# A change to a kernel

A Trainium2 kernel in raw Bass. Each change is traced through the code before it is run; then its result is given, and at the end why.

## The inputs

From the reference program:

~~~python
kernel_name = 'mk_cond_resid_d1_seqx_r2_8d1098'
_drawn_inputs = setup_inputs
def setup_inputs(seed: int=0):
    np.random.seed(seed)
    _w = jnp.asarray
    def _rec_inputs():
        import jax
        import jax.numpy as jnp
        _rk = jax.random.key(seed)
        x = -0.0003929 + 0.9999 * jax.random.normal(jax.random.fold_in(_rk, 1), (64, 128, 2048), jnp.float32)
        _lenS = 128 - jax.random.randint(jax.random.fold_in(_rk, 7), (64,), 0, max(1, 128 // 4) + 1, jnp.int32)
        _lenS2 = 128 - jax.random.randint(jax.random.fold_in(_rk, 8), (64,), 0, max(1, 128 // 4) + 1, jnp.int32)
        itok_B_8_3872 = jax.random.randint(jax.random.fold_in(_rk, 11), (64,), 8, 3873, jnp.int32)
        return (x, itok_B_8_3872)
    x, itok_B_8_3872 = _rec_inputs()
    def _L0_cond_setup():
        import math
        import jax, jax.numpy as jnp
        import numpy as np
        H, N, B, L = (128, 64, 16, 2048)
        DT_MIN, DT_MAX = (0.001, 0.1)
        def _get_kernel(log_dt, C, log_A_real, A_imag, length):
            Cc = C[..., 0] + 1j * C[..., 1]
            dt = jnp.exp(log_dt)
            A = -jnp.exp(log_A_real) + 1j * A_imag
            dtA = A * dt[:, None]
            P = dtA[:, :, None] * jnp.arange(length, dtype=jnp.float32)
            Cs = Cc * (jnp.exp(dtA) - 1.0) / A
            K = 2.0 * jnp.einsum('hn,hnl->hl', Cs, jnp.exp(P)).real
            return K
        key = jax.random.key(seed)
        ks = jax.random.split(key, 6)
        u = jax.random.normal(ks[0], (B, H, L), dtype=jnp.float32)
        length = jax.random.randint(ks[1], (B,), 0, L)
        log_dt = jax.random.uniform(ks[2], (H,), dtype=jnp.float32) * (math.log(DT_MAX) - math.log(DT_MIN)) + math.log(DT_MIN)
        C = jax.random.normal(ks[3], (H, N, 2), dtype=jnp.float32)
        log_A_real = jnp.log(0.5 * jnp.ones((H, N), dtype=jnp.float32))
        A_imag = math.pi * jnp.broadcast_to(jnp.arange(N, dtype=jnp.float32), (H, N))
        D = jax.random.normal(ks[4], (H,), dtype=jnp.float32)
        return {'u': u, 'length': length, 'log_dt': log_dt, 'C': C, 'log_A_real': log_A_real, 'A_imag': A_imag, 'D': D}
    _L0_cond_all = _L0_cond_setup()
    _L0_cond_in = {k: v for k, v in _L0_cond_all.items() if k in ('log_dt', 'C', 'log_A_real', 'A_imag', 'D')}
    del _L0_cond_all
    return {'x': x, 'itok_B_8_3872': itok_B_8_3872, 'L0_cond_log_dt': _L0_cond_in['log_dt'], 'L0_cond_C': _L0_cond_in['C'], 'L0_cond_log_A_real': _L0_cond_in['log_A_real'], 'L0_cond_A_imag': _L0_cond_in['A_imag'], 'L0_cond_D': _L0_cond_in['D']}
def setup_inputs(seed=0):
    import zlib
    import numpy as np
    out = dict(_drawn_inputs(seed))
    spreads = {'L0_cond_log_A_real': (-0.6931471824645996, 0.2)}
    factors = {}
    for name, (base, spread) in spreads.items():
        noise = np.random.default_rng([zlib.crc32(name.encode()), seed]).standard_normal(out[name].shape)
        drawn = base * np.exp(spread * noise) if base else spread * noise
        out[name] = jnp.asarray(drawn.astype(out[name].dtype))
    for name, factor in factors.items():
        out[name] = (out[name] * factor).astype(out[name].dtype)
    return out
~~~

## The kernel

This version passes the check below. Parts that the changes do not touch are left out, as marked.

~~~python
import math
from contextlib import ExitStack
import concourse.bass as bass
from concourse import mybir
ALU = mybir.AluOpType
ACT = mybir.ActivationFunctionType
F32 = mybir.dt.float32
F32R = mybir.dt.float32r
I32 = mybir.dt.int32
B, H, L, N = 64, 128, 2048, 64
P = 128
BLK = 128
CHUNK = 2 * BLK
HALF = L // 2
CPH = HALF // CHUNK
NC = 2 * CPH
SQ = 16
SLOTS = 6
GROUPS = H // SLOTS
KROW = 384
PAD = BLK - 1
POWERS = [2 ** k for k in range(11)]
NPOW = len(POWERS)
R_POW = POWERS.index(CHUNK)
A_POW = POWERS.index(SQ)
EVERY = (NC - 1) * B
LAST = [slice(0, 512), slice(512, 768), slice(768, HALF)]
STRIDE = 4
NEXP = len(POWERS[::STRIDE])
BANKS = 5
STEPS = [("R", 0), ("R", 1),
         ("B1", 12), ("B2", 12), ("X1", 12), ("Y1", 12),
         ("B1", 8), ("B2", 8), ("X1", 8), ("Y1", 8), ("X2", 8), ("Y2", 8),
         ("Y1", 0), ("Y1", 4), ("Y2", 0),
         ("B1", 0), ("B1", 4), ("B2", 0), ("B2", 4),
         ("X1", 0), ("X1", 4), ("X2", 0)]
SWAPPED = ("X2", "Y2")
EARLY = 8
T_K = len(STEPS)
K_GROUPS = [range(0, 1), range(1, 5), range(5, 9), range(9, 13), range(13, 16)]
SIGN = {("R", 1): 1, "Y1": 0, "Y2": 1, "B2": 1}
BY_VECTOR = [STEPS.index(k) for k in [("B1", 4), ("B2", 4), ("X1", 4)]]
WARM, WARM_Y, WARM_B = 12, 16, 8
ROUND = 1.5 * 2.0 ** 23
def s4d_kernel(nc, x, length, log_dt, C, log_A_real, A_imag, D, out):
    ctx = ExitStack()
    with ctx:
        def sb(name, shape, dt=F32):
            return ctx.enter_context(nc.sbuf_tensor(name, shape, dt))
        def sem(name):
            return ctx.enter_context(nc.semaphore(name))
        krows = nc.dram_tensor("krows", [H, KROW], F32)
        prm = sb("prm", [P, 1 + N])
        cin = sb("cin", [P, 2 * N])
        aim = sb("aim", [P, N])
        dvec = sb("dvec", [P, SQ])
        pw = sb("pw", [P, NPOW])
        rnd = sb("rnd", [P, 2])
        ilen = sb("ilen", [P, 1], I32)
        flen = sb("flen", [P, 1])
        ex0 = sb("ex0", [P, 1 + N])
        wide = sb("wide", [P, 3 * NPOW * N])
        em1 = sb("em1", [P, N])
        small = sb("small", [P, 7, N])
        lre_flat = sb("lre", [P, NPOW * N])
        lim_flat = sb("lim", [P, NPOW * N])
        NXY = sb("NXY", [P, SQ, 2, 3, N])
        mag_flat = sb("mag", [P, NPOW * N])
        NR = sb("NR", [P, 2, 3, 2, N])
        sgn = sb("sgn", [P, 2])
        ksb = sb("ksb", [P, SQ, P])
        ident = sb("ident", [P, P])
        W1 = sb("W1", [P, 2, H, SQ])
        W2 = sb("W2", [P, 2, H, SQ])
        B1 = sb("B1", [P, H, SQ])
        B2 = sb("B2", [P, H, SQ])
        q1 = sb("q1", [P, NPOW * N])
        q2 = sb("q2", [P, NPOW * N])
        q3 = sb("q3", [P, NPOW * N])
        q4 = sb("q4", [P, NPOW * N])
        RV = sb("RV", [P, 8, H])
# ... lines 82 to 92 left out
        zhi = [sb(f"zhi{i}", [P, NC * B], F32R) for i in range(2)]
        zlo = [sb(f"zlo{i}", [P, NC * B], F32R) for i in range(2)]
        ehi = [sb(f"ehi{i}", [P, P], F32R) for i in range(2)]
        elo = [sb(f"elo{i}", [P, P], F32R) for i in range(2)]
        eod = [sb(f"eod{i}", [P, P]) for i in range(2)]
        tw1, tw2 = (room[:, i].rearrange("p (a b c) -> p a b c", a=2, b=SQ) for i in (5, 6))
        pf = [sb("pf0", [P, 2, CHUNK]), room[:, 7].rearrange("p (a q) -> p a q", a=2)]
        fhi = [sb(f"fhi{i}", [P, CHUNK], F32R) for i in range(2)]
        flo = [sb(f"flo{i}", [P, CHUNK], F32R) for i in range(2)]
        traw = [sb(f"traw{i}", [P, CHUNK]) for i in range(2)]
        thi = [sb(f"thi{i}", [P, CHUNK], F32R) for i in range(2)]
        tlo = [sb(f"tlo{i}", [P, CHUNK], F32R) for i in range(2)]
        npn = NPOW * N
        def view(t, a=0):
            return t[:, a:a + npn].rearrange("p (k n) -> p k n", n=N)
        arg = view(q4)
        lre = view(lre_flat[:])
        NB = room[:].rearrange("p s t -> p (s t)").rearrange("p (i c n) -> p i c n", i=SQ, n=N)
        mag = view(mag_flat[:])
        sn, sh = (view(ksb[:].rearrange("p g t -> p (g t)"), q * npn) for q in range(2))
        cs = view(wide, npn)
        bsel = NXY[:].rearrange("p i t c n -> p (i t c n)")[:, 0:H * SQ].rearrange("p (h i) -> p h i", i=SQ)
        nb_temps = [xall[:, 4 + q // 2, q % 2 * (HALF // 2):(q % 2 + 1) * (HALF // 2)] for q in range(4)]
        ang, lim = view(wide), view(lim_flat[:])
        whole = wide[:, 2 * npn:3 * npn]
        def bank(name):
            return ctx.enter_context(nc.psum_tensor(name, [P, 512], F32))
        xt = [bank("xt_even"), bank("xt_odd")]
        vb = [bank(f"v{i}") for i in range(2)]
        yb = [[bank(f"y{i}{k}") for k in range(2)] for i in range(2)]
        pro = [vb[0], vb[1], yb[0][0], yb[0][1], yb[1][0]]
        k_banks = [yb[0][1], yb[0][0], yb[1][0], yb[0][0], yb[1][0]]
        b0 = yb[1][1][:, CHUNK:CHUNK + 2 * SQ].rearrange("p (w b) -> p w b", w=2)
        turns = yb[1][1][:, 0:2 * 4 * N].rearrange("p (c k n) -> p c k n", c=2, n=N)
        l1r, norm, g_re, g_im, t1, t2, t3 = (small[:, i, :] for i in range(7))
        ar, ai = ex0[:, 1:1 + N], aim[:]
        s_prm = sem("s_prm")
        s_ca = sem("s_ca")
        s_len = sem("s_len")
        s_round = sem("s_round")
        s_rounded = sem("s_rounded")
        s_pool0 = sem("s_pool0")
        s_dve = sem("s_dve")
        s_gp = sem("s_gp")
        s_arg = sem("s_arg")
        s_ang = sem("s_ang")
        s_sin = sem("s_sin")
        s_lam = sem("s_lam")
        s_ex0 = sem("s_ex0")
        s_norm = sem("s_norm")
        s_g = sem("s_g")
        s_nb = sem("s_nb")
        s_nxy = sem("s_nxy")
        s_turns = sem("s_turns")
        s_xdup = sem("s_xdup")
        s_xydup = sem("s_xydup")
        s_blate = sem("s_blate")
        s_bdup = sem("s_bdup")
        s_fill = [sem(f"s_fill{b}") for b in range(BANKS)]
        s_free = [sem(f"s_free{b}") for b in range(BANKS)]
        s_rot = sem("s_rot")
        s_kfill = sem("s_kfill")
        s_khalf = sem("s_khalf")
        s_bsel = sem("s_bsel")
        s_ksb = sem("s_ksb")
        s_kfin = sem("s_kfin")
        s_b0 = sem("s_b0")
        s_pf0 = sem("s_pf0")
        s_mask = sem("s_mask")
        s_xini = sem("s_xini")
        s_gpa = sem("s_gpa")
        s_swap = sem("s_swap")
        s_pe = sem("s_pe")
        s_yini = sem("s_yini")
        s_kz0 = sem("s_kz0")
        s_angles = sem("s_angles")
        s_whole = sem("s_whole")
        s_d = sem("s_d")
        s_kd_next = sem("s_kd_next")
        s_kz = sem("s_kz")
        s_kd_first = sem("s_kd_first")
        s_kd_eight = sem("s_kd_eight")
        s_kd_rest = sem("s_kd_rest")
        s_x = [sem(f"s_x{i}") for i in range(SLOTS)]
        s_out = [sem(f"s_out{i}") for i in range(SLOTS)]
        s_t = [sem(f"s_t{i}") for i in range(2)]
        s_tr = sem("s_tr")
        s_et = sem("s_et")
        s_in = sem("s_in")
        s_turn1 = sem("s_turn1")
        s_mid1 = sem("s_mid1")
        s_pairs = sem("s_pairs")
        s_turn2 = sem("s_turn2")
        s_mid2 = sem("s_mid2")
        s_fours = sem("s_fours")
        s_mid3 = sem("s_mid3")
        s_evens = sem("s_evens")
        s_turn4 = sem("s_turn4")
        s_mid4 = sem("s_mid4")
        s_states = sem("s_states")
        s_intra = sem("s_intra")
        s_y = sem("s_y")
        s_uhi = sem("s_uhi")
        s_ulo = sem("s_ulo")
# ... lines 197 to 207 left out
        s_pf = sem("s_pf")
        x_v = x.rearrange("b h (m f t) -> h f b m t", f=2, t=CHUNK)
        o_v = out.rearrange("b h (m f t) -> h f b m t", f=2, t=CHUNK)
        def groups(eng, body):
            for j in range(SLOTS):
                body(0, j)
            for j in range(SLOTS):
                body(1, j)
            with eng.Fori(2, GROUPS - 1) as g:
                for j in range(SLOTS):
                    body(g, j)
            for h in range((GROUPS - 1) * SLOTS, H):
                body(h // SLOTS, h % SLOTS)
        def e_bank(j):
            return yb[(j + 1) % 2][1][:, 0:2 * P]
        def on(g, j, d):
            return g + (j + d) // SLOTS, (j + d) % SLOTS
        def chan(g, j):
            return g * SLOTS + j
        def chunks(t):
            return t[:, 0:NC * B].rearrange("p (c b) -> p c b", b=B)
        def exists(g, j, d):
            return not isinstance(g, int) or 0 <= chan(g, j) + d < H
        def level(eng, link, table, turn, temps, k):
            m = 2 ** k
            old, new = slice(SQ - m, SQ), slice(SQ - 2 * m, SQ - m)
            re, im, re_new, im_new = table(old, 0), table(old, 1), table(new, 0), table(new, 1)
            rest = list(re.shape)[2:]
            if len(rest) == 2:
                c, s = (t.unsqueeze(1).unsqueeze(1).broadcast_to([P, m] + rest) for t in turn)
                rc, is_, rs, ic = (t[:, 0:2 * m * N].rearrange("p (m a n) -> p m a n", m=m, a=2) for t in temps)
            else:
                c, s = (t.unsqueeze(1).broadcast_to([P, m] + rest) for t in turn)
                rc, is_, rs, ic = (t[:, 0:m * N].rearrange("p (m n) -> p m n", m=m) for t in temps)
            eng.tensor_tensor(rc, re, c, ALU.mult)
# ... lines 243 to 247 left out
        def filled(eng, t):
            eng.wait_ge(s_fill[t % BANKS], t // BANKS + 1)
        def four(t):
            name, i = STEPS[t]
            if name == "R":
                return pro[t % BANKS][:, 0:3 * H].rearrange("p (k h) -> p k h", h=H)
            if name in SWAPPED:
                return pro[t % BANKS][:, 0:EARLY * SQ // 2].rearrange("p (h i) -> p h i", h=EARLY)
            return pro[t % BANKS][:].rearrange("p (h i) -> p h i", i=4)
        def place(t):
            name, i = STEPS[t]
            if name == "R":
                return RV[:, i:6:2, :]
            if name in SWAPPED:
                return W2[:, SWAPPED.index(name), 0:EARLY, i:i + SQ // 2]
            return {"B1": B1[:], "B2": B2[:], "X1": W1[:, 0], "Y1": W1[:, 1]}[name][:, :, i:i + 4]
        def sign(t):
            column = SIGN.get(STEPS[t], SIGN.get(STEPS[t][0]))
            return None if column is None else sgn[:, column:column + 1]
        def tables_placed(eng):
            for t in range(T_K - BANKS, T_K):
                eng.wait_ge(s_free[t % BANKS], t // BANKS + 1)
        def store_last(eng, cols, f):
            j = (H - 1) % SLOTS
            m = slice(cols.start // CHUNK, cols.stop // CHUNK)
            eng.dma_start(o_v[H - 1, f, :, m],
                          xs[j][f * B:(f + 1) * B, :].rearrange("p (m t) -> p m t", t=CHUNK)[:, m]).then_inc(s_out[j], 16)
        def k_part(k):
            g = K_GROUPS[k]
            return ksb[:, g[0]:g[-1] + 1, :], k_banks[k][:, 0:len(g) * P].rearrange("p (g t) -> p g t", t=P)
        block = ctx.enter_context(nc.Block())
        @block.sync
        def _(sp):
            sp.dma_start(prm[:, 0:1], log_dt.rearrange("(h a) -> h a", a=1)).then_inc(s_prm, 16)
            sp.dma_start(prm[:, 1:1 + N], log_A_real).then_inc(s_prm, 16)
            sp.dma_start(cin[:], C.rearrange("h n c -> h (n c)")).then_inc(s_ca, 16)
            sp.dma_start(aim[:], A_imag).then_inc(s_ca, 16)
            for f in range(2):
                sp.dma_start(ilen[f * B:(f + 1) * B, :], length.rearrange("(b a) -> b a", a=1)).then_inc(s_len, 16)
            def load_x(g, j):
                for f in range(2):
                    sp.dma_start(xs[j][f * B:(f + 1) * B, :].rearrange("p (m t) -> p m t", t=CHUNK),
                                 x_v[chan(g, j), f]).then_inc(s_x[j], 16)
            def store(g, j):
                for f in range(2):
                    sp.dma_start(o_v[chan(g, j), f],
                                 xs[j][f * B:(f + 1) * B, :].rearrange("p (m t) -> p m t", t=CHUNK)
                                 ).then_inc(s_out[j], 16)
            def load_t(g, j):
                src = bass.AP(krows.ap().tensor, chan(g, j) * KROW, [[1, P], [1, CHUNK]])
                sp.dma_start(traw[j % 2][:], src).then_inc(s_t[j % 2], 16)
            def store_k(c, g, done):
                dst = bass.AP(krows.ap().tensor, (8 * g[0] + c) * KROW, [[SQ, SQ], [8 * KROW, len(g)], [1, SQ]])
                sp.dma_start(dst, ksb[c * SQ:(c + 1) * SQ, g[0]:g[-1] + 1, c * SQ:(c + 1) * SQ]).then_inc(done, 16)
            def swap(w, half):
                to, by = (slice(half * N, half * N + N) for half in (half, 1 - half))
                sp.dma_start(W2[to, w, EARLY:, :], W1[by, w, EARLY:, :]).then_inc(s_swap, 16)
            for j in range(4):
                load_x(0, j)
            sp.wait_ge(s_pool0, 1)
            sp.dma_start(dvec[SQ - 1:P:SQ, :], D.rearrange("(g c) -> c g", c=8),
                         allow_slow_non_contiguous=True).then_inc(s_d, 16)
            sp.dma_start(krows.ap()[:, CHUNK:CHUNK + PAD], zpad[:]).then_inc(s_kz, 16)
            sp.wait_ge(s_nb, 3)
            for j in range(4, SLOTS):
                load_x(0, j)
            sp.wait_ge(s_kfin, 1)
            for c in range(2):
                store_k(c, range(0, 1), s_kd_first)
            sp.wait_ge(s_kz, 16)
            sp.wait_ge(s_kd_first, 16 * 2)
            for j in range(2):
                load_t(0, j)
            tables_placed(sp)
            sp.dma_start(bsel[0:N], B1[0:N]).then_inc(s_bsel, 16)
            sp.dma_start(bsel[N:P], B2[N:P]).then_inc(s_bsel, 16)
            for c in range(2, 8):
                store_k(c, range(0, 1), s_kd_eight)
            sp.wait_ge(s_kd_eight, 16 * 6)
            def slot(g, j):
                h = chan(g, j)
                start = isinstance(g, int) and g == 0
                early = isinstance(g, int) and g < 2
                if exists(g, j, 3) and not (start and j + 3 < SLOTS):
                    if exists(g, j, -3):
                        sp.wait_ge(s_out[(j + 3) % SLOTS], 32 * on(g, j, 3)[0])
                    load_x(*on(g, j, 3))
                if early and 2 <= h <= 5:
                    sp.wait_ge(s_kfin, 2)
                    for c in range(2 * h - 4, 2 * h - 2):
                        store_k(c, range(1, 5), s_kd_next)
                if early and h == 6:
                    sp.wait_ge(s_kd_next, 16 * 8)
                if early and 6 <= h <= 9:
                    sp.wait_ge(s_kfin, 3)
# ... lines 343 to 363 left out
        def _(pool):
            done = [0]
            def link(ins):
                done[0] += 1
                ins.then_inc(s_gp, 1)
                pool.wait_ge(s_gp, done[0])
            link(pool.memset(zpad[:], 0.0))
            link(pool.memset(ident[:], 0.0))
            link(pool.affine_select(out=ident[:], in_=ident[:], compare_op=ALU.not_equal, fill=1.0, base=0,
                                    pattern=[[-1, P]], channel_multiplier=1))
            link(pool.iota(mask[0:B, :], pattern=[[2 * CHUNK, CPH], [1, CHUNK]], base=0, channel_multiplier=0))
            link(pool.iota(mask[B:P, :], pattern=[[2 * CHUNK, CPH], [1, CHUNK]], base=CHUNK, channel_multiplier=0))
            pool.memset(sgn[0:N, 0:1], 1.0)
            pool.memset(sgn[N:P, 0:1], -1.0)
# ... lines 378 to 409 left out
            def b_table(i, c):
                return NB[:, i, 1 + c, :]
            link(level(pool, link, b_table, fine[0], nb_temps, 0))
            for k in range(1, 4):
                level(pool, link, b_table, fine[k], nb_temps, k).then_inc(s_nb, 1)
                pool.wait_ge(s_nb, k)
            late = slice(0, SQ // 2)
            pool.tensor_copy(NB[:, late, 3, :], NB[:, late, 2, :]).then_inc(s_blate, 1)
            pool.wait_ge(s_nxy, 4)
            pool.tensor_copy(NXY[:, late, 0, 2, :], NXY[:, late, 0, 0, :]).then_inc(s_xdup, 1)
            for n in range(2):
                part = mask[:, n * 512:(n + 1) * 512]
                pool.tensor_scalar(part, part, flen[:, 0:1], None, ALU.is_lt).then_inc(s_mask, 1)
            tables_placed(pool)
            def f_low(g, j):
                pool.wait_ge(s_fhi, chan(g, j) + 1)
                if exists(g, j, -2):
                    pool.wait_ge(s_y, 2 * chan(g, j) - 2)
                pool.tensor_tensor(flo[j % 2][:], pf[j % 2][:, 1, ::-1], fhi[j % 2][:].bitcast(F32),
                                   ALU.subtract).then_inc(s_flo, 1)
            def t_low(g, j):
                pool.wait_ge(s_thi, chan(g, j) + 1)
                pool.tensor_tensor(tlo[j % 2][:], traw[j % 2][:, ::-1], thi[j % 2][:].bitcast(F32),
                                   ALU.subtract).then_inc(s_tlo, 1)
            def channel(g, j):
                h, k = chan(g, j), j % 2
                w1 = W1[:, :, h, :].unsqueeze(3).broadcast_to([P, 2, SQ, SQ])
                w2 = W2[:, :, h, :].unsqueeze(3).broadcast_to([P, 2, SQ, SQ])
                b1 = B1[:, h, :].unsqueeze(1).unsqueeze(1).broadcast_to([P, 2, SQ, SQ])
                b2 = B2[:, h, :].unsqueeze(1).unsqueeze(1).broadcast_to([P, 2, SQ, SQ])
                if exists(g, j, -2):
                    pool.wait_ge(s_pf, h - 1)
# ... lines 442 to 462 left out
        def _(act):
            def copy(dst, src):
                return act.activation(dst, src, ACT.Copy)
            def x_high(g, j):
                act.wait_ge(s_tr, 2 * chan(g, j) + 1)
                copy(uhi[j % 3][:], xt[0][:]).then_inc(s_uhi, 1)
            def x_odd(g, j):
                act.wait_ge(s_tr, 2 * chan(g, j) + 2)
                copy(uod[j % 3][:], xt[1][:]).then_inc(s_uod, 1)
            act.wait_ge(s_arg, 1)
            for k in range(1, NEXP):
                act.activation(arg[:, k, :], arg[:, 0, :], ACT.Copy, scale=float(POWERS[STRIDE * k])).then_inc(s_arg, 1)
            act.wait_ge(s_pool0, 1)
            act.wait_ge(s_round, 1)
            act.activation(whole[:, 0:NEXP * N], q2[:, 0:NEXP * N], ACT.Identity, bias=rnd[:, 0:1],
                           scale=1.0 / math.log(2.0)).then_inc(s_rounded, 1)
            act.wait_ge(s_rounded, 1)
# ... lines 480 to 485 left out
            act.wait_ge(s_whole, 1)
            act.activation(q1[:], q1[:], ACT.Identity, bias=rnd[:, 1:2]).then_inc(s_whole, 1)
            act.wait_ge(s_ang, 1)
            sn_flat, sh_flat = (t.rearrange("p k n -> p (k n)") for t in (sn, sh))
            act.activation(sh_flat, flat, ACT.Sin, scale=0.5).then_inc(s_sin, 1)
            act.activation(sn_flat, flat, ACT.Sin).then_inc(s_sin, 1)
            act.wait_ge(s_sin, 1)
            act.activation(sh_flat, sh_flat, ACT.Square, scale=math.sqrt(2.0)).then_inc(s_sin, 1)
            act.wait_ge(s_sin, 3)
            act.activation(cs.rearrange("p k n -> p (k n)"), sh_flat, ACT.Identity, bias=pw[:, 0:1],
                           scale=-1.0).then_inc(s_sin, 1)
            act.wait_ge(s_lam, 1)
            copy(NXY[:, SQ - 1, 0, 0, :], lre[:, 0, :])
            copy(NXY[:, SQ - 1, 0, 1, :], lim[:, 0, :]).then_inc(s_xini, 1)
            act.wait_ge(s_lam, 2)
            copy(turns[:, 0], lre[:, A_POW:A_POW + 4, :])
            copy(turns[:, 1], lim[:, A_POW:A_POW + 4, :]).then_inc(s_turns, 1)
            act.wait_ge(s_lam, 3)
            for c, part in enumerate((lre, lim)):
                copy(NR[:, c], part[:, R_POW:, :].unsqueeze(2).broadcast_to([P, 3, 2, N])).then_inc(s_rot, 1)
            act.wait_ge(s_pool0, 1)
            def take(first, last):
                for t in range(STEPS.index(first), STEPS.index(last) + 1):
                    if t not in BY_VECTOR:
                        filled(act, t)
                        if sign(t) is None:
                            copy(place(t), four(t)).then_inc(s_free[t % BANKS], 1)
                        else:
                            act.activation(place(t), four(t), ACT.Copy, scale=sign(t)).then_inc(s_free[t % BANKS], 1)
            def double_b(i):
                copy(NB[:, i, 0::3, :], NB[:, i, 1:3, :]).then_inc(s_bdup, 1)
            def double_xy(i, table):
                copy(NXY[:, i, table, 2, :], NXY[:, i, table, 0, :]).then_inc(s_xydup, 1)
            take(("R", 0), ("R", 1))
            act.wait_ge(s_nb, 1)
            double_b(slice(12, 16))
            take(("B1", 12), ("B2", 12))
            take(("X1", 12), ("Y1", 12))
            act.wait_ge(s_nb, 2)
            double_b(slice(8, 12))
            act.wait_ge(s_nxy, 2)
            double_xy(slice(8, 16), slice(0, 2))
            take(("B1", 8), ("Y2", 8))
            act.wait_ge(s_nxy, 3)
            double_xy(slice(0, SQ // 2), 1)
            take(("Y1", 0), ("Y2", 0))
            act.wait_ge(s_nb, 3)
            copy(NB[:, 0:SQ // 2, 0, :], NB[:, 0:SQ // 2, 1, :]).then_inc(s_bdup, 1)
            take(("B1", 0), ("B2", 4))
            for t in range(STEPS.index(("B1", 0)), STEPS.index(("B2", 4)) + 1):
                act.wait_ge(s_free[t % BANKS], t // BANKS + 1)
            act.wait_ge(s_nxy, 4)
            copy(b0[:, 0], B1[:, 0, :])
            copy(b0[:, 1], B2[:, 0, :]).then_inc(s_b0, 1)
            take(("X1", 0), ("X2", 0))
            act.wait_ge(s_kfill, 1)
            act.wait_ge(s_d, 17)
            k_all, k_bank = k_part(0)
            copy(k_all, k_bank).then_inc(s_kz0, 1)
            act.wait_ge(s_kz0, 1)
            at_zero = [t.rearrange("p g (c i) -> p g c i", i=SQ)[:, 0, :, SQ - 1] for t in (k_all, k_bank)]
            act.activation(at_zero[0], at_zero[1], ACT.Identity, bias=dvec[:, 0:1]).then_inc(s_kfin, 1)
            def k_copy(k):
                act.wait_ge(s_kfill, k + 1)
                copy(*k_part(k)).then_inc(s_ksb, 1)
            def e_high(g, j):
                act.wait_ge(s_et, chan(g, j) + 1)
                copy(ehi[j % 2][:], e_bank(j)[:, 0:P]).then_inc(s_ehi, 1)
            def e_odd(g, j):
                copy(eod[j % 2][:], e_bank(j)[:, P:2 * P]).then_inc(s_eod, 1)
            def f_high(g, j):
                if exists(g, j, -1):
                    act.wait_ge(s_pf, chan(g, j))
                else:
                    act.wait_ge(s_pf0, 2)
                if exists(g, j, -2):
                    act.wait_ge(s_y, 2 * chan(g, j) - 2)
                copy(fhi[j % 2][:], pf[j % 2][:, 1, ::-1]).then_inc(s_fhi, 1)
            def t_high(g, j):
                act.wait_ge(s_t[j % 2], 16 * (chan(g, 0) // 2 + j // 2 + 1))
                copy(thi[j % 2][:], traw[j % 2][:, ::-1]).then_inc(s_thi, 1)
            def turned_halves(dst, src):
                copy(dst[0:N], src[N:P])
                return copy(dst[N:P], src[0:N])
            def turn_odds(g, j):
                act.wait_ge(s_in, chan(g, j) + 1)
                turned_halves(turned[j % 2][:, 0:3], chunks(vb[j % 2])[:, 1:6:2]).then_inc(s_turn1, 1)
            def turn_pairs(g, j):
                act.wait_ge(s_pairs, chan(g, j) + 1)
                turned_halves(turned[j % 2][:, 3:5], chunks(vb[j % 2])[:, 2:5:2]).then_inc(s_turn2, 1)
            def turn_evens(g, j):
                act.wait_ge(s_evens, chan(g, j) + 1)
                turned_halves(turned[j % 2][:, 0:3], chunks(vb[j % 2])[:, 2:7:2]).then_inc(s_turn4, 1)
            def z_high(g, j):
                act.wait_ge(s_states, chan(g, j) + 1)
                copy(zhi[j % 2][:, B:], vb[j % 2][:, B:NC * B]).then_inc(s_zhi, 1)
            def slot(g, j):
                here, one, two = (g, j), on(g, j, 1), on(g, j, 2)
# ... lines 584 to 624 left out
        def _(dve):
            done = [0]
            def link(ins):
                done[0] += 1
                ins.then_inc(s_dve, 1)
                dve.wait_ge(s_dve, done[0])
            def less(dst, src, high):
                return dve.tensor_tensor(dst, src, high.bitcast(F32), ALU.subtract)
            def x_low(g, j):
                dve.wait_ge(s_uhi, chan(g, j) + 1)
                return less(ulo[j % 3][:], xt[0][:], uhi[j % 3][:]).then_inc(s_ulo, 1)
# ... lines 636 to 638 left out
            def reduced(step, k, r, src):
                if step == 0:
                    return dve.tensor_scalar(r, src, -87.0, 87.0, ALU.max, ALU.min)
                if step == 1:
                    return dve.tensor_scalar(k, r, LOG2E, ROUND, ALU.mult, ALU.add)
                if step == 2:
                    return dve.tensor_scalar(k, k, ROUND, None, ALU.subtract)
                part = LN2A if step == 3 else LN2B
                return dve.scalar_tensor_tensor(out=r, in0=k, scalar=-part, in1=r, op0=ALU.mult, op1=ALU.add)
            def series(q, k, r, two_k):
                dve.tensor_scalar(two_k.bitcast(I32), k, 127.0, float(2 ** 23), ALU.add, ALU.mult)
                link(dve.tensor_scalar(q, r, 1.0 / math.factorial(7), None, ALU.mult))
                for d in range(6, 0, -1):
                    link(dve.scalar_tensor_tensor(out=q, in0=q, scalar=1.0 / math.factorial(d), in1=r,
                                                  op0=ALU.add, op1=ALU.mult))
            def times_two_k(dst, q, two_k):
                return dve.scalar_tensor_tensor(out=dst, in0=q, scalar=1.0, in1=two_k, op0=ALU.add, op1=ALU.mult)
            dve.wait_ge(s_prm, 16 * 2)
            k, r, q = whole[:, 0:1 + N], q2[:, 0:1 + N], q3[:, 0:1 + N]
            for step in range(5):
                link(reduced(step, k, r, prm[:]))
# ... lines 660 to 666 left out
            n = NEXP * N
            k, r, q, src = whole[:, 0:n], q2[:, 0:n], q3[:, 0:n], arg[:, 0:NEXP, :].rearrange("p k n -> p (k n)")
            dve.wait_ge(s_arg, NEXP)
            reduced(0, k, r, src).then_inc(s_round, 1)
# ... lines 671 to 707 left out
            def powers(lo, hi, parts):
                for to, by in parts:
                    ins = dve.tensor_tensor(to[:, lo:hi], mag[:, lo:hi], by[:, lo:hi], ALU.mult)
                ins.then_inc(s_lam, 1)
# ... lines 712 to 718 left out
            link(ins)
            dve.tensor_tensor(NXY[:, SQ - 1, 1, 0, :], t2, t1, ALU.add)
            dve.tensor_tensor(NXY[:, SQ - 1, 1, 1, :], t3, em1[:], ALU.subtract).then_inc(s_yini, 1)
            dve.wait_ge(s_turns, 1)
            temps = [xt[0], q2, xt[1], q4]
            coarse = [(turns[:, 0, k], turns[:, 1, k]) for k in range(4)]
            def both(i, c):
                return NXY[:, i, :, c, :]
            def y_table(i, c):
                return NXY[:, i, 1, c, :]
            def x_table(i, c):
                return NXY[:, i, 0, c, :]
            dve.wait_ge(s_xini, 1)
            dve.wait_ge(s_yini, 1)
            link(level(dve, link, both, coarse[0], temps, 0))
            powers(R_POW, NPOW, [(lim, sn), (lre, cs)])
            level(dve, link, both, coarse[1], temps, 1).then_inc(s_nxy, 1)
            dve.wait_ge(s_nxy, 1)
            level(dve, link, both, coarse[2], temps, 2).then_inc(s_nxy, 1)
            dve.wait_ge(s_nxy, 2)
            level(dve, link, y_table, coarse[3], temps, 3).then_inc(s_nxy, 1)
            dve.wait_ge(s_nxy, 3)
            level(dve, link, x_table, coarse[3], temps, 3).then_inc(s_nxy, 1)
            for k in range(2):
                dve.memset(zhi[k][:, 0:B].bitcast(F32), 0.0)
                dve.memset(zlo[k][:, 0:B].bitcast(F32), 0.0)
            for t in BY_VECTOR:
                filled(dve, t)
                if sign(t) is None:
                    dve.tensor_copy(place(t), four(t)).then_inc(s_free[t % BANKS], 1)
                else:
                    dve.tensor_scalar(place(t), four(t), sign(t), None, ALU.mult).then_inc(s_free[t % BANKS], 1)
            def add_d(g):
                k0 = ksb[:, g, :].rearrange("p g (c i) -> p g c i", i=SQ)[:, :, :, SQ - 1]
                d0 = dvec[:, g].unsqueeze(2).broadcast_to([P, g.stop - g.start, 8])
                dve.wait_ge(s_d, 17)
                dve.tensor_tensor(k0, k0, d0, ALU.add).then_inc(s_kfin, 1)
            square = [P, SQ, SQ]
            def first_table(n):
                w1, w2 = (w[:, n, 0, :].unsqueeze(2).broadcast_to(square) for w in (W1, W2))
                b1, b2 = (b0[:, w].unsqueeze(1).broadcast_to(square) for w in range(2))
                prod1, prod2 = (t[:, n * CHUNK:(n + 1) * CHUNK] for t in (yb[0][0], q2))
                dve.tensor_tensor(prod1.rearrange("p (b c) -> p b c", b=SQ), w1, b1, ALU.mult)
                link(dve.tensor_tensor(prod2.rearrange("p (b c) -> p b c", b=SQ), w2, b2, ALU.mult))
                dve.tensor_tensor(pf[0][:, n], prod1, prod2, ALU.subtract if n else ALU.add).then_inc(s_pf0, 1)
            def e_low(g, j):
                dve.wait_ge(s_eod, chan(g, j) + 1)
                less(elo[j % 2][:], e_bank(j)[:, 0:P], ehi[j % 2][:]).then_inc(s_elo, 1)
            def choose(g, j, part):
                a = part * 512
                dve.memset(tick[:, part:part + 1], 0.0)
                dve.copy_predicated(xs[j][:, a:a + 512], mask[:, a:a + 512], yb[j % 2][part][:]).then_inc(s_pred, 1)
            def choose_last(n, cols):
                j = (H - 1) % SLOTS
                src = (yb[j % 2][0][:], yb[j % 2][1][:, 0:CHUNK], vb[(j + 1) % 2][:, 0:CHUNK])[n]
                dve.memset(tick[:, 2 + n:3 + n], 0.0)
                dve.copy_predicated(xs[j][:, cols], mask[:, cols], src).then_inc(s_pred, 1)
            def times(out, src, h, k, other):
                return dve.scalar_tensor_tensor(out=out, in0=src, scalar=RV[:, k:k + 1, h], in1=other,
                                                op0=ALU.mult, op1=ALU.add)
            def pairs(g, j):
                h, z, m, w = chan(g, j), chunks(vb[j % 2]), mid[j % 2], turned[j % 2]
                dve.wait_ge(s_turn1, h + 1)
                times(m[:], w[:, 0:3], h, 1, z[:, 2:7:2]).then_inc(s_mid1, 1)
                dve.wait_ge(s_mid1, h + 1)
                times(z[:, 2:7:2], z[:, 1:6:2], h, 0, m[:]).then_inc(s_pairs, 1)
            def fours(g, j):
                h, z, m, w = chan(g, j), chunks(vb[j % 2]), mid[j % 2], turned[j % 2]
                dve.wait_ge(s_turn2, h + 1)
                times(m[:, 0:2], w[:, 3:5], h, 3, z[:, 4:7:2]).then_inc(s_mid2, 1)
                dve.wait_ge(s_mid2, h + 1)
                times(z[:, 6:3:-2], z[:, 4:1:-2], h, 2, m[:, 1::-1]).then_inc(s_fours, 1)
                dve.wait_ge(s_fours, h + 1)
                times(m[:, 2], w[:, 3], h, 5, z[:, 6]).then_inc(s_mid3, 1)
                dve.wait_ge(s_mid3, h + 1)
                times(z[:, 6], z[:, 2], h, 4, m[:, 2]).then_inc(s_evens, 1)
            def odds(g, j):
                h, z, m, w = chan(g, j), chunks(vb[j % 2]), mid[j % 2], turned[j % 2]
                dve.wait_ge(s_turn4, h + 1)
                times(m[:], w[:, 0:3], h, 1, z[:, 3:8:2]).then_inc(s_mid4, 1)
                dve.wait_ge(s_mid4, h + 1)
                times(z[:, 3:8:2], z[:, 2:7:2], h, 0, m[:]).then_inc(s_states, 1)
            def z_low(g, j):
                dve.wait_ge(s_zhi, chan(g, j) + 1)
                less(zlo[j % 2][:, B:], vb[j % 2][:, B:NC * B], zhi[j % 2][:, B:]).then_inc(s_zlo, 1)
            def slot(g, j):
# ... lines 805 to 825 left out
                if isinstance(g, int) and g == 0 and j == 1:
                    dve.wait_ge(s_ksb, 1)
                    add_d(slice(1, 5))
                if isinstance(g, int) and g == 0 and j == 4:
                    dve.wait_ge(s_ksb, 4)
                    add_d(slice(5, SQ))
            dve.wait_ge(s_b0, 1)
            tables_placed(dve)
# ... lines 834 to 847 left out
        def _(pe):
            pe.wait_ge(s_pool0, 1)
            def keep_warm(n, t):
                if t >= BANKS:
                    pe.wait_ge(s_free[t % BANKS], t // BANKS)
                for _ in range(n):
                    pe.transpose(pro[t % BANKS][:, 0:P], ident[:], ident[:])
            def turn_x(g, j, par):
                pe.wait_ge(s_x[j], 32 * (g + 1))
                if exists(g, j, -1):
                    pe.wait_ge(s_uod if par else s_ulo, chan(g, j))
                for c in range(CPH):
                    b = 2 * c + par
                    mm = pe.transpose(xt[par][:, c * P:(c + 1) * P], xs[j][:, b * BLK:(b + 1) * BLK], ident[:])
                mm.then_inc(s_tr, 1)
            def turn_e(g, j):
                if exists(g, j, -1):
                    pe.wait_ge(s_pe, chan(g, j))
                else:
                    pe.wait_ge(s_pf0, 1)
                if exists(g, j, -3):
                    pe.wait_ge(s_pred, 2 * chan(g, j) - 4)
                pe.transpose(e_bank(j)[:, 0:P], pf[j % 2][:, 0, 0:P], ident[:])
                pe.transpose(e_bank(j)[:, P:2 * P], pf[j % 2][:, 0, P:2 * P], ident[:]).then_inc(s_et, 1)
            def three(o, a_hi, a_lo, b_hi, b_lo, start, stop):
                pe.matmul(o, a_hi, b_hi, start=start, stop=False, skip_group_check=True)
                pe.matmul(o, a_hi, b_lo, start=False, stop=False, skip_group_check=True)
                return pe.matmul(o, a_lo, b_hi, start=False, stop=stop, skip_group_check=True)
            def chunk_sums(g, j):
                h, k = chan(g, j), j % 2
                cols = slice(0, EVERY)
                v = vb[k][:, B:NC * B]
                pe.wait_ge(s_uhi, h + 1)
# ... lines 881 to 889 left out
            def last_piece(g, j, c):
                return c == CPH - 1 and not exists(g, j, 1)
            def y_cols(g, j, c):
                if last_piece(g, j, c):
                    return vb[(j + 1) % 2][:, 0:CHUNK]
                return yb[j % 2][c // 2][:, (c % 2) * CHUNK:(c % 2 + 1) * CHUNK]
            def toep_even(g, j, c):
                k, b = j % 2, slice(c * P, (c + 1) * P)
                if c == 0:
                    pe.wait_ge(s_tlo, chan(g, j) + 1)
                    if not exists(g, j, -1):
                        pe.wait_ge(s_pf0, 2)
                    if exists(g, j, -2):
                        pe.wait_ge(s_pred, 2 * chan(g, j) - 2)
                if last_piece(g, j, c):
                    pe.wait_ge(s_zlo, H - 1)
                three(y_cols(g, j, c), uhi[j % 3][:, b], ulo[j % 3][:, b], thi[k][:], tlo[k][:],
                      c % 2 == 0 or last_piece(g, j, c), False)
            def toep_odd(g, j, c):
                k, b = j % 2, slice(c * P, (c + 1) * P)
                mm = pe.matmul(y_cols(g, j, c)[:, BLK:2 * BLK], uod[j % 3][:, b], traw[k][:, :BLK - 1:-1], start=False,
                               stop=False, skip_group_check=True)
                if c == CPH - 1:
                    mm.then_inc(s_intra, 1)
            def from_state(g, j, c):
                k, b = j % 2, slice(c * P, (c + 1) * P)
                if c == 0:
                    pe.wait_ge(s_flo, chan(g, j) + 1)
                    pe.wait_ge(s_zlo, chan(g, j) + 1)
                mm = three(y_cols(g, j, c), zhi[k][:, b], zlo[k][:, b], fhi[k][:], flo[k][:], False,
                           c % 2 == 1 or not exists(g, j, 1))
                if c % 2 or c == 2 and not exists(g, j, 1):
                    mm.then_inc(s_y, 1)
# ... lines 923 to 948 left out
            def source(t, r):
                name, i = STEPS[t]
                if name == "R":
                    return NR[:, i, r]
                if name in ("B1", "B2"):
                    a = 0 if name == "B1" else 2
                    return NB[:, i + r, a:a + 2, :]
                a = 1 if name in SWAPPED else 0
                return NXY[:, i + r, 0 if name[0] == "X" else 1, a:a + 2]
            def turn(first, last):
                for t in range(STEPS.index(first), STEPS.index(last) + 1):
                    if t >= BANKS:
                        pe.wait_ge(s_free[t % BANKS], t // BANKS)
                    name = STEPS[t][0]
                    n = EARLY if name in SWAPPED else P
                    for r in range({"R": 3, "X2": SQ // 2, "Y2": SQ // 2}.get(name, 4)):
                        if name == "R":
                            dst = pro[t % BANKS][:, r * P:(r + 1) * P]
                        elif name in SWAPPED:
                            dst = pro[t % BANKS][:, r:EARLY * SQ // 2:SQ // 2]
                        else:
                            dst = pro[t % BANKS][:, r:512:4]
                        mm = pe.transpose(dst, source(t, r)[0:n].rearrange("p c n -> p (c n)"), ident[0:n, 0:n])
                    mm.then_inc(s_fill[t % BANKS], 1)
            def yk(rows, g):
                return W1[rows, 1, 8 * g:8 * g + 8, :].rearrange("p c i -> p (c i)")
            def bk(table, rows, g):
                return table[rows, 8 * g:8 * g + 8, :].rearrange("p c i -> p (c i)")
            def k_fenced(k):
                re, im = slice(0, N), slice(N, P)
                for n, g in enumerate(K_GROUPS[k]):
                    mm = pe.matmul(k_banks[k][:, n * P:(n + 1) * P], yk(re, g), bk(B1, re, g), start=n == 0, stop=False,
                                   skip_group_check=True)
                mm.then_inc(s_khalf, 1)
                pe.wait_ge(s_khalf, k + 1)
                for n, g in enumerate(K_GROUPS[k]):
                    mm = pe.matmul(k_banks[k][:, n * P:(n + 1) * P], yk(im, g), bk(B2, im, g), start=False, stop=True,
                                   skip_group_check=True)
                mm.then_inc(s_kfill, 1)
            def k_rest(k):
                pe.wait_ge(s_bsel, 32)
                every = slice(0, P)
                for n, g in enumerate(K_GROUPS[k]):
                    mm = pe.matmul(k_banks[k][:, n * P:(n + 1) * P], yk(every, g), bk(bsel, every, g), start=True, stop=True)
                mm.then_inc(s_kfill, 1)
            pe.wait_ge(s_rot, 2)
            turn(("R", 0), ("R", 1))
            pe.wait_ge(s_bdup, 1)
            turn(("B1", 12), ("B2", 12))
            pe.wait_ge(s_nxy, 1)
            turn(("X1", 12), ("Y1", 12))
            keep_warm(WARM, STEPS.index(("B1", 8)))
            pe.wait_ge(s_bdup, 2)
            turn(("B1", 8), ("B2", 8))
            pe.wait_ge(s_nxy, 2)
            turn(("X1", 8), ("Y1", 8))
            pe.wait_ge(s_xydup, 1)
            turn(("X2", 8), ("Y2", 8))
            keep_warm(WARM_Y, STEPS.index(("Y1", 0)))
            pe.wait_ge(s_nxy, 3)
            turn(("Y1", 0), ("Y1", 4))
            pe.wait_ge(s_xydup, 2)
            turn(("Y2", 0), ("Y2", 0))
            keep_warm(WARM_B, STEPS.index(("B1", 0)))
            pe.wait_ge(s_bdup, 3)
            turn(("B1", 0), ("B1", 4))
            pe.wait_ge(s_blate, 1)
            turn(("B2", 0), ("B2", 4))
            pe.wait_ge(s_nxy, 4)
            turn(("X1", 0), ("X1", 4))
            pe.wait_ge(s_xdup, 1)
            turn(("X2", 0), ("X2", 0))
            for t in range(STEPS.index(("Y1", 0)), STEPS.index(("B2", 4)) + 1):
                pe.wait_ge(s_free[t % BANKS], t // BANKS + 1)
            k_fenced(0)
            turn_x(0, 0, 0)
            turn_x(0, 0, 1)
            turn_e(0, 0)
            turn_x(0, 1, 0)
            turn_x(0, 1, 1)
            chunk_sums(0, 0)
            turn_e(0, 1)
            turn_x(0, 2, 0)
            turn_x(0, 2, 1)
            chunk_sums(0, 1)
            groups(pe, slot)
_INS = ['x', 'itok_B_8_3872', 'L0_cond_log_dt', 'L0_cond_C', 'L0_cond_log_A_real', 'L0_cond_A_imag', 'L0_cond_D']
def kernel(**inputs):
    import numpy as _np
    import concourse.bacc as _bacc
    from concourse import mybir as _mybir
    from concourse.bass_utils import run_bass_kernel_spmd as _run
    nc = _bacc.Bacc("TRN2", target_bir_lowering=False, num_devices=1)
    arrays, args = {}, []
    for name in _INS:
        a = _np.ascontiguousarray(inputs[name])
        arrays[f"in_{name}_dram"] = a
        args.append(nc.dram_tensor(f"in_{name}_dram", a.shape, _mybir.dt.from_np(a.dtype), kind="ExternalInput").ap())
    out = nc.dram_tensor("out_0_dram", inputs["x"].shape, _mybir.dt.float32, kind="ExternalOutput").ap()
    s4d_kernel(nc, *args, out)
    r = _run(nc, [arrays], core_ids=[0])
    return r.results[0]["out_0_dram"]
~~~

## The check

Each version is built for the chip and then run in the instruction-level simulator with its race detector on. The run must end, and the outputs must be finite and agree with the reference within bounds. A version can fail by a data race, a semaphore race, a deadlock, NaN or inf, wrong values, a read of memory that it has not written, or a refusal by the build. The simulator fills memory that was never written with NaN and refuses most reads of bytes that still belong to an earlier tile.

## Change 1, to the kernel above

~~~diff
--- before.py
+++ after.py
@@ -30,17 +30,17 @@
 BANKS = 5
 STEPS = [("R", 0), ("R", 1),
          ("B1", 12), ("B2", 12), ("X1", 12), ("Y1", 12),
-         ("B1", 8), ("B2", 8), ("X1", 8), ("Y1", 8), ("X2", 8), ("Y2", 8),
-         ("Y1", 0), ("Y1", 4), ("Y2", 0),
+         ("B1", 8), ("B2", 8), ("X1", 8), ("Y1", 8),
+         ("Y1", 0), ("Y1", 4), ("X2", 8), ("Y2", 8),
          ("B1", 0), ("B1", 4), ("B2", 0), ("B2", 4),
-         ("X1", 0), ("X1", 4), ("X2", 0)]
+         ("X1", 0), ("X1", 4), ("X2", 0), ("Y2", 0)]
 SWAPPED = ("X2", "Y2")
 EARLY = 8
 T_K = len(STEPS)
 K_GROUPS = [range(0, 1), range(1, 5), range(5, 9), range(9, 13), range(13, 16)]
 SIGN = {("R", 1): 1, "Y1": 0, "Y2": 1, "B2": 1}
 BY_VECTOR = [STEPS.index(k) for k in [("B1", 4), ("B2", 4), ("X1", 4)]]
-WARM, WARM_Y, WARM_B = 12, 16, 8
+WARM, WARM_B = 6, 6
 ROUND = 1.5 * 2.0 ** 23
 def s4d_kernel(nc, x, length, log_dt, C, log_A_real, A_imag, D, out):
     ctx = ExitStack()
@@ -308,6 +308,10 @@
             sp.dma_start(dvec[SQ - 1:P:SQ, :], D.rearrange("(g c) -> c g", c=8),
                          allow_slow_non_contiguous=True).then_inc(s_d, 16)
             sp.dma_start(krows.ap()[:, CHUNK:CHUNK + PAD], zpad[:]).then_inc(s_kz, 16)
+            sp.wait_ge(s_nxy, 2)
+            sp.dma_start(NXY[:, SQ // 2:, :, 2, :], NXY[:, SQ // 2:, :, 0, :]).then_inc(s_xydup, 16)
+            sp.wait_ge(s_nxy, 3)
+            sp.dma_start(NXY[:, 0:SQ // 2, 1, 2, :], NXY[:, 0:SQ // 2, 1, 0, :]).then_inc(s_xydup, 16)
             sp.wait_ge(s_nb, 3)
             for j in range(4, SLOTS):
                 load_x(0, j)
@@ -514,21 +518,12 @@
                             act.activation(place(t), four(t), ACT.Copy, scale=sign(t)).then_inc(s_free[t % BANKS], 1)
             def double_b(i):
                 copy(NB[:, i, 0::3, :], NB[:, i, 1:3, :]).then_inc(s_bdup, 1)
-            def double_xy(i, table):
-                copy(NXY[:, i, table, 2, :], NXY[:, i, table, 0, :]).then_inc(s_xydup, 1)
             take(("R", 0), ("R", 1))
             act.wait_ge(s_nb, 1)
             double_b(slice(12, 16))
-            take(("B1", 12), ("B2", 12))
-            take(("X1", 12), ("Y1", 12))
             act.wait_ge(s_nb, 2)
             double_b(slice(8, 12))
-            act.wait_ge(s_nxy, 2)
-            double_xy(slice(8, 16), slice(0, 2))
-            take(("B1", 8), ("Y2", 8))
-            act.wait_ge(s_nxy, 3)
-            double_xy(slice(0, SQ // 2), 1)
-            take(("Y1", 0), ("Y2", 0))
+            take(("B1", 12), ("Y2", 8))
             act.wait_ge(s_nb, 3)
             copy(NB[:, 0:SQ // 2, 0, :], NB[:, 0:SQ // 2, 1, :]).then_inc(s_bdup, 1)
             take(("B1", 0), ("B2", 4))
@@ -537,7 +532,7 @@
             act.wait_ge(s_nxy, 4)
             copy(b0[:, 0], B1[:, 0, :])
             copy(b0[:, 1], B2[:, 0, :]).then_inc(s_b0, 1)
-            take(("X1", 0), ("X2", 0))
+            take(("X1", 0), ("Y2", 0))
             act.wait_ge(s_kfill, 1)
             act.wait_ge(s_d, 17)
             k_all, k_bank = k_part(0)
@@ -993,22 +988,19 @@
                 mm.then_inc(s_kfill, 1)
             pe.wait_ge(s_rot, 2)
             turn(("R", 0), ("R", 1))
+            keep_warm(WARM, STEPS.index(("B1", 12)))
             pe.wait_ge(s_bdup, 1)
             turn(("B1", 12), ("B2", 12))
             pe.wait_ge(s_nxy, 1)
             turn(("X1", 12), ("Y1", 12))
-            keep_warm(WARM, STEPS.index(("B1", 8)))
             pe.wait_ge(s_bdup, 2)
             turn(("B1", 8), ("B2", 8))
             pe.wait_ge(s_nxy, 2)
             turn(("X1", 8), ("Y1", 8))
-            pe.wait_ge(s_xydup, 1)
-            turn(("X2", 8), ("Y2", 8))
-            keep_warm(WARM_Y, STEPS.index(("Y1", 0)))
             pe.wait_ge(s_nxy, 3)
             turn(("Y1", 0), ("Y1", 4))
-            pe.wait_ge(s_xydup, 2)
-            turn(("Y2", 0), ("Y2", 0))
+            pe.wait_ge(s_xydup, 16)
+            turn(("X2", 8), ("Y2", 8))
             keep_warm(WARM_B, STEPS.index(("B1", 0)))
             pe.wait_ge(s_bdup, 3)
             turn(("B1", 0), ("B1", 4))
@@ -1018,6 +1010,8 @@
             turn(("X1", 0), ("X1", 4))
             pe.wait_ge(s_xdup, 1)
             turn(("X2", 0), ("X2", 0))
+            pe.wait_ge(s_xydup, 32)
+            turn(("Y2", 0), ("Y2", 0))
             for t in range(STEPS.index(("Y1", 0)), STEPS.index(("B2", 4)) + 1):
                 pe.wait_ge(s_free[t % BANKS], t // BANKS + 1)
             k_fenced(0)
~~~

### Trace

1. The hunks, in order.
- `STEPS`: moves ("Y1",0), ("Y1",4) ahead of ("X2",8), ("Y2",8) and puts ("Y2",0) last. All step numbers and `t % BANKS` banks from 10 on are affected.
- `WARM, WARM_B = 6, 6`, and `WARM_Y` goes.
- SP: two new SBUF-to-SBUF DMAs fill slot 2 of `NXY`, each adding 16 to `s_xydup`, after waits for `s_nxy` 2 and 3.
- ACT: `double_xy` and its `s_nxy` 2 and 3 waits go, `double_b(slice(8, 12))` moves earlier, and the `take` ranges merge.
- ACT: the last `take` ends at ("Y2",0).
- PE: `keep_warm` moves to step 2, the 16-wait precedes X2/Y2 at 8, and a 32-wait precedes Y2 at 0.

2. New numbering, by hand: 0,1 R; 2 B1_12; 3 B2_12; 4 X1_12; 5 Y1_12; 6 B1_8; 7 B2_8; 8 X1_8; 9 Y1_8; 10 Y1_0; 11 Y1_4; 12 X2_8; 13 Y2_8; 14 B1_0; 15 B1_4; 16 B2_0; 17 B2_4; 18 X1_0; 19 X1_4; 20 X2_0; 21 Y2_0. `T_K` stays 22. `BY_VECTOR` becomes 15, 17, 19. The PE turn order and the ACT take order both follow the list, and 15, 17 and 19 fall to DVE.

3. Do the `take` ranges cover every step once? R gives 0 and 1; ("B1",12) to ("Y2",8) gives 2 to 13; ("B1",0) to ("B2",4) gives 14 and 16; ("X1",0) to ("Y2",0) gives 18, 20 and 21. With DVE's three, all 22 are drained. Per bank, each fill of t waits for the drain of t-5, so counts rise in order.

4. Can the new order deadlock? ACT waits for `s_nb` 2 before draining step 2. Pool's printed `b_table` levels raise `s_nb` with no wait on ACT's drains, so this ends. SP's `s_nxy` waits depend on DVE's table chain, which needs `s_xini`, `s_yini`, `s_turns` and its own increments. The inputs to that chain were issued earlier on SP (`prm`, `cin`, `aim`). PE's `s_bdup` 3 comes after ACT has drained 13, and PE fills 13 before that wait. No cycle appears in the printed lines; some of the DVE prologue is left out.

5. Are the new DMAs legal, and are their sources written? `NXY[:, SQ // 2:, :, 2, :]` is [128, 8, 2, 64] fp32 with a 64-element contiguous run, dim 0 steps one partition, and the whole pattern stays in the row. `s_nxy` 2 means the levels up to k=2 are done, so rows 8 to 15 exist for both tables. `s_nxy` 3 means rows 0 to 7 of table 1 exist. Pool's `s_xdup` copy writes table 0 slot 2 of rows 0 to 7, which neither DMA writes. DVE's later levels read rows 8 to 15, slots 0 and 1, and never slot 2. The bytes do not collide.

6. Does the PE wait on `s_xydup` pick out the first DMA? The lines are
`sp.dma_start(NXY[:, SQ // 2:, :, 2, :], ...).then_inc(s_xydup, 16)`, then `sp.wait_ge(s_nxy, 3)`, then the second `sp.dma_start(...).then_inc(s_xydup, 16)`. PE has `pe.wait_ge(s_xydup, 16)`.
SP never waits for the first DMA's completion before it issues the second. The wait for `s_nxy` 3 orders the second DMA after DVE's Y level, which has no tie to the first DMA's landing. PE passed `s_nxy` 3 itself before turning Y1_0 and Y1_4, so the second DMA may already be in flight when PE reaches the 16-wait.

7. What may satisfy 16? The Trainium skill's DMA page says a DMA's increment is made of contributions from engines that finish independently, that DMAs on one queue are not ordered in completion, and that two DMAs in flight on one semaphore can meet a threshold before the earlier one has landed. So 15 from the first plus 1 from the second is possible, or 16 made wholly of a faster second DMA. PE's X2_8 then reads `NXY[:, 8+r, 0, 1:3]`, whose slot 2 may not be written. The 32-wait is sound, being the total. Elsewhere the printed code waits on totals of DMAs in flight: `s_prm` 32, `s_bsel` 32, `s_kd_first` 32 with `s_kd_eight` kept apart. This 16-wait is a partial one that different, unordered increments can meet.

8. Remaining place: the bank under `k_fenced(0)`. `k_banks[0]` is `yb[0][1]`, which is also `pro[3]`. Steps in bank 3 are now 3, 8, 13 and 18. Before, 18 was B2_4 and the loop to `STEPS.index(("B2", 4))` waited for its drain, `s_free[3] >= 4`. Now the loop runs 10 to 17, and bank 3 is asked only for 13: `s_free[3] >= 3`. Step 18 is X1_0.

9. Does another wait cover step 18's drain? PE's fill of 19 waits for 14, of 20 for 15, and of 21 for 16; `s_xdup` and `s_xydup` come from Pool and SP. None covers it. ACT meanwhile waits for drains up to 17 and for `s_nxy` 4, copies `b0` twice, and only then reads bank 3 in `take(("X1", 0), ...)`. PE is released by the same drain of 17 and can start `start=n == 0` into bank 3 at once. The write to columns 0 to 127 is therefore unordered with ACT's read of all 512 columns: a second real fault, and by timing a likely overwrite. Its place in PE's program is after step 21, well behind the 16-wait.

10. Other readers. Y1 (5, 9, 10, 11), B1 (2, 6, 14, 15) and B2 (3, 7, 16, 17) are all covered by the loop's per-bank counts. `keep_warm` at step 2 writes `pro[2]` before its first fill, with no wait because 2 < 5. `keep_warm` at step 14 waits for the drain of 9 in bank 4. `tables_placed` covers 17 to 21, so `bsel`, which overlays `NXY`, is loaded after the Y2_0 drain. The left-out parts of `channel`, `chunk_sums`, `level` and `slot` decide nothing here.

11. Two faults stand: the partial wait on `s_xydup` shared by two unordered DMAs, and the unordered reuse of bank 3 by `k_fenced(0)`. The semaphore fault lies in the dependency itself on every schedule, because nothing orders the second increment against the wait. It also sits earlier in PE's program. The bank fault is nearly certain in time but comes later. The forecast is a semaphore race, with the data race on bank 3 as the alternative if increments of one queue count as ordered.

Verdict before the run: it fails with a semaphore race (chance of passing: 4 in 100).

### Result

The version failed with a semaphore race.

~~~text
SemaphoreRace: PE (I-3082) waits for semaphore $119 s_xydup >= 16, which can be met by SP (I-70) (incremented it to 16) and also by SP (I-72) (incremented it to 32): on hardware the wait may pass after either.
~~~

## Trying a fix

Steps 6 and 7 found it: `s_xydup` >= 16 on PE (I-3082) is the partial wait, and SP's I-70 and I-72 are the two DMAs' increments. SP must await the first before issuing the second. Steps 8 and 9's bank fault is mended too, through step 18's drain.

~~~diff
--- before.py
+++ after.py
@@ -312,4 +312,5 @@
             sp.dma_start(NXY[:, SQ // 2:, :, 2, :], NXY[:, SQ // 2:, :, 0, :]).then_inc(s_xydup, 16)
             sp.wait_ge(s_nxy, 3)
+            sp.wait_ge(s_xydup, 16)
             sp.dma_start(NXY[:, 0:SQ // 2, 1, 2, :], NXY[:, 0:SQ // 2, 1, 0, :]).then_inc(s_xydup, 16)
             sp.wait_ge(s_nb, 3)
@@ -1013,5 +1014,5 @@
             pe.wait_ge(s_xydup, 32)
             turn(("Y2", 0), ("Y2", 0))
-            for t in range(STEPS.index(("Y1", 0)), STEPS.index(("B2", 4)) + 1):
+            for t in range(STEPS.index(("Y1", 0)), STEPS.index(("X1", 0)) + 1):
                 pe.wait_ge(s_free[t % BANKS], t // BANKS + 1)
             k_fenced(0)
~~~

The second increment now follows the full 16 that PE counts, so only the first DMA can meet that wait; 32 remains the total. PE's loop now ends at step 18 and asks for `s_free[3]` >= 4 before `k_fenced(0)`. ACT drains 18 without needing `k_fenced(0)`, so no cycle arises. Left-out uses of banks whose last steps moved remain the main risk. Chance of passing: 87 in 100.

The patched version passed the check.

The pass confirms the semaphore cure; the bank 3 hunk had no run of its own, and nothing ran on a chip. "SP must await the first before issuing the second" is too strong: a second semaphore would also do. The patch gives up the overlap of the two DMAs and holds SP's later `load_x` calls behind the first. PE also waits for step 18's drain before `k_fenced(0)`.

## Why change 1 failed

An increment that a wait did not count is safe when ordered after the wait, or after the increments that the wait counted; here it was neither. Before the change, ACT could raise `s_xydup` again only after `take(("B1", 8), ("Y2", 8))`, whose last fill PE issued behind its own wait.

By the Trainium skill's DMA page a chip could be harmed too: PE could transpose stale `NXY` bytes. Not run.

The trace in hindsight. Steps 6 and 7 decided it. The second fault, of steps 8 and 9, holds by recount of the printed lines, but no run reports it. "Nearly certain in time" in step 11 is a timing guess, not run. The pass supports step 4: under the simulator the reordered schedule does not deadlock, with both added waits in place.

To carry over. When DMAs share one semaphore, check for every wait below the total that each increment it does not count is ordered after the wait or after the increments that it counts, or give each DMA its own semaphore. A completion wait between the DMAs is one way to get that order. When numbered steps are reordered, recount which drains a loop over a step range still covers for a reused bank.
